# A change to a kernel

A Trainium2 kernel in raw Bass for eight cores. Each change is traced through the code before it is run; then its result is given, and at the end why.

## The inputs

The reference program's inputs, by name, type and shape, before any split over the cores:

~~~text
x: float32 [2, 256, 512]
ctx_4096: float32 [2, 512, 512]
L0_xattn_x1_scale: float32 [1]
L0_xattn_x1_zp: float32 [1]
L0_xattn_x2_scale: float32 [1]
L0_xattn_x2_zp: float32 [1]
L0_ffn_gate_w: float32 [1376, 512]
L0_ffn_up_w: float32 [1376, 512]
L0_ffn_down_w: float32 [512, 1376]
L0_ffn_gate_scale: float32 []
L0_ffn_up_scale: float32 []
L0_ffn_down_scale: float32 []
L1_xattn_Wq: float32 [512, 4096]
L1_xattn_Wk: float32 [512, 512]
L1_xattn_Wv: float32 [512, 512]
L1_xattn_Wo: float32 [4096, 512]
L1_ffn_gate_w: float32 [512, 8]
L1_ffn_expert_w: float32 [8, 512, 512]
L2_xattn_Wq: float32 [512, 4096]
L2_xattn_Wk: float32 [512, 1024]
L2_xattn_Wv: float32 [512, 1024]
L2_xattn_Wo: float32 [4096, 512]
L2_xattn_q_norm_w: float32 [128]
L2_xattn_k_norm_w: float32 [128]
L2_ffn_w1: int32 [5504, 64]
L2_ffn_s1: float32 [11008]
L2_ffn_w2: int32 [5504, 64]
L2_ffn_s2: float32 [11008]
L2_ffn_w3: int32 [5504, 64]
L2_ffn_s3: float32 [11008]
L3_xattn_Wq: float32 [512, 512]
L3_xattn_bq: float32 [512]
L3_xattn_Wk: float32 [512, 512]
L3_xattn_bk: float32 [512]
L3_ffn_router_weight: float32 [64, 512]
L3_ffn_router_bias: float32 [64]
L3_ffn_expert_bias: float32 [64, 512]
~~~

## The kernel

This version passes the check below. Parts that the changes do not touch are left out, as marked.

~~~python
from collections import Counter
from contextlib import ExitStack
import concourse.bass as bass
from concourse import mybir
F32 = mybir.dt.float32
F32R = mybir.dt.float32r
BF16 = mybir.dt.bfloat16
I32 = mybir.dt.int32
ALU = mybir.AluOpType
ACT = mybir.ActivationFunctionType
AX = mybir.AxisListType
CORES = 8
P = 128
B, SQ, D = 2, 256, 512
SC = 512
QUARTERS = CORES // B
OWN = SQ // QUARTERS
KT = D // P
TT = SQ // P
CT = SC // P
KV = SC + SQ
KVT = KV // P
HD = 128
HEADS = 32
KV_HEADS = {2: 4, 4: 8}
GROUPS = 8
PAIR = 2
INTER = 1376
IT = -(-INTER // P)
EXPERTS = 8
ROUTED = 64
GROUP = 64
HALF = GROUP // 2
HT = 12
ROUND = 1.5 * 2.0 ** 23
MID = 128.0
BIG = 3.0e38
MSB = (4, None, ALU.arith_shift_right)
LSB = (28, 28, ALU.logical_shift_left, ALU.arith_shift_right)
def tiles_of(block):
    return TT if block <= 4 else 1
def nibble_of(kind, column):
    return int((kind * HALF + column * INTER) % (2 * GROUP) >= GROUP)
def classes(kind, nibble):
    r = [x for x in range(4) if nibble_of(kind, x) == nibble]
    return slice(r[0], r[1] + 1, r[1] - r[0])
CHUNKS = [("w1", 0), ("w3", 0), ("w1", 1), ("w3", 1), ("w1", 2), ("w3", 2), *[("w2", k) for k in range(4)]]
BUFFERS = 3
SLOT = 2048
POOL_SHARE = {"w_gu": 0.75, "w_dn": 0, "w_o4": 0.5, "w_xk": 1}
def parts_of(n):
    return 3 if CHUNKS[n][0] == "w2" else 2
def scaled(n):
    return [("DM", n, i) for i in range(parts_of(n))]
def chunk_width(n):
    return 3 * D if CHUNKS[n][0] == "w2" else SLOT
def slot_of(load):
    return load[0]
def array_of(load):
    return load[1]
def width_of(load):
    return {"w_dn": D, "w_gu": SLOT // 2}.get(array_of(load), SLOT)
def piece(step):
    _, load, i, n = step
    size = width_of(load) // n
    share = POOL_SHARE.get(array_of(load), 0.625)
    return i * size, i * size + int(size * share), i * size + size
def lo_parts(step):
    lo, mid, hi = piece(step)
    return int(mid > lo) + int(mid < hi)
def split(load, n=1):
    return [(k, load, i, n) for i in range(n) for k in ("HI", "LO")]
def loaded(slot, array, row):
    load = (slot, array, row)
    return [("W", load), *split(load)]
def adds(step):
    k = step[0]
    if k == "W":
        return {"dma_" + slot_of(step[1]): 16}
    if k == "PK":
        return {f"dma_pk{step[1] % BUFFERS}": 16}
    if k == "SC":
        return {f"dma_scale{step[1] % 2}": 16}
    if k == "DS":
        return {"nib": 1}
    if k == "DM":
        return {"dq": 1}
    if k == "HI":
        return {"hi_" + slot_of(step[1]): 1}
    if k == "LO":
        return {"lo_" + slot_of(step[1]): lo_parts(step)}
    if k == "K":
        return {"g_full": 1, "g_done": 1, "hi": 1}
    if k == "KN":
        return {"g_full": 1, "g_done": 1, "k_sq": 1, "k_ln": 1, "k_r": 1}
    if k == "QT":
        return {"g_full": 1, "g_done": 1, "hi": 1, "q_sq": 1}
    if k == "QN":
        return {"g_full": 1, "g_done": 1, "q_ln": 1, "rq": 1}
    if k in ("V", "PV", "q"):
        return {"g_full": 1, "g_done": 1, "hi": 1}
    if k in ("Wo", "E", "gate", "qmm", "ck", "cq", "cpv", "rl", "rm", "fold4"):
        return {"g_full": 1, "g_done": 1}
    if k == "xnT":
        return {"t_full": 1, "t_done": 1, "hi": 1}
    if k in ("xqT", "xT", "ct", "rt"):
        return {"t_full": 1, "t_done": 1}
    if k == "S":
        return {"s_full": 1, "s_max": 1, "bias": 1}
    if k == "X":
        return {"exp": 1}
    if k == "R":
        return {"rinv": 1, "p_ready": 1}
    if k in ("T", "KT"):
        return {"t_full": 2, "t_done": 2, "hi": 2}
    if k == "GU":
        return {"g_full": 1, "g_done": 1, "silu": 1, "hi": 1, "inner": 1}
    if k == "GT":
        return {"i_full": 1, "silu": 1, "i_done": 1}
    if k == "D":
        return {"y_full": TT} if step[1] == IT - 1 else {"d_full": 1}
    if k == "D2":
        return {"d_full": 1}
    if k == "bn":
        return {"var": 1, "rstd": 1}
    if k == "xn":
        return {"xn": 1}
    return {}
class Counts:
    def __init__(self):
        self.value = Counter(g_done=2, t_done=2)
    def at(self, sem, more=0):
        return self.value[sem] + more
    def any(self, sem, more=0):
        return self.value[sem] + more > 0
    def even(self, sem, more=0):
        return (self.value[sem] + more) % 2
    def passed(self, step):
        self.value.update(adds(step))
def followed(block, jobs):
    out = []
    for tt in range(tiles_of(block)):
        out += [*jobs[tt], ("bn", block, tt)]
    return out + [("xn", block, tt) for tt in range(tiles_of(block))]
def turned(block):
    return [("xnT", tt) for tt in range(tiles_of(block))]
def start_steps():
    return [("start",), *followed(0, [[]] * TT), ("scale",), *[("xqT", tt) for tt in range(TT)], ("quantise",),
            *loaded("A", "w_gu", 0), ("sums",), *followed(1, [[("qmm", tt)] for tt in range(TT)]),
            ("W", ("dn0", "w_dn", 0)), ("W", ("B", "w_gu", 1))]
def ffn_steps():
    def gu(i):
        return [*loaded("AB"[i % 2], "w_gu", i)] if i < IT else []
    def dn(i):
        return [*loaded(f"dn{i % 2}", "w_dn", i)] if i < IT else []
    out = [("begin",), *turned(1), *split(("dn0", "w_dn", 0)), *split(("B", "w_gu", 1)), ("context",), ("GU", 0), *gu(2), *dn(1), ("W", ("C", "w_k2", 0))]
    beside = [*[[("lows", kt)] for kt in range(KT)], *[split(("C", "w_k2", 0), 4)[2 * i:2 * i + 2] for i in range(4)], [("gate_split",)]]
    for i in range(IT - 1):
        out += [("GU", i + 1), *gu(i + 3)]
        out += beside.pop(0) if beside else []
        if i + 1 == IT - 2:
            out += [*loaded("B", "w_v2", 0)]
        if i + 1 == IT - 1:
            out += [*loaded("A", "w_q2", 0)]
        out += [("D", i), *dn(i + 2)]
    return out + [("V", 0, 0), ("D", IT - 1), *followed(2, [[("Yadd", tt)] for tt in range(TT)])]
def attention1_steps():
    units = 8 * GROUPS
    per_kv = units // KV_HEADS[2]
    def brought(load, n):
        parts = split(load, n)
        return [[("W", load), *parts[0:2]], *[parts[i:i + 2] for i in range(2, 2 * n, 2)]]
    out = [("begin",), ("V", 1, 0), ("V", 2, 0), *turned(2), ("V", 3, 0), ("K", 0, 0), *[("V", m, 0) for m in range(CT, KVT)],
           *loaded("B", "w_o2", 0), ("K", 0, 1), ("q", 0, 0), ("q", 0, 1),
           ("S", 0), ("S", 1), ("X", 0), ("R", 0), ("X", 1), ("R", 1), ("K", 1, 0)]
    pieces = brought(("A", "w_q2", 1), 2)
    for u in range(units - 2):
        j, r = divmod(u, 8)
        more = j + 1 < GROUPS
        out += [("S", u + 2), ("T", u), ("X", u + 2)]
        if r == 0 and j:
            out += [("PV", 2 * j - 1)]
        if r == 1 and j:
            out += [("Wo", 2)]
        if r == 2 and j:
            out += [("Wo", 3)]
        if r == 3 and more:
            out += [("q", j + 1, 0)]
        if u % per_kv in (per_kv - 6, per_kv - 4) and per_kv < u < units - per_kv:
            out += [("K", u // per_kv + 1, (u % per_kv - per_kv + 6) // 2)]
        if u == 0:
            out += [("K", 1, 1)]
        if r == 5:
            out += [("PV", 2 * j)]
        if r == 6:
            out += [*([("q", j + 1, 1)] if more else []), ("Wo", 0)]
        if r == 7:
            out += [("Wo", 1)]
        if r == 2 and j:
            pieces = brought(("B", "w_o2", j), 4)
        if r == 6 and j + 2 < GROUPS:
            pieces = brought(("A", "w_q2", j + 2), 4)
        if r == 6 and j + 2 == GROUPS:
            pieces = brought(("A", "w_ex", 0), 4)
        out += [*(pieces.pop(0) if pieces else []), ("R", u + 2)]
    return out + [("W", ("B", "w_ex", 1)), ("W", ("A", "w_ex", 2)), ("T", units - 2), ("Wo", 0), ("T", units - 1), ("Wo", 1), ("PV", 2 * GROUPS - 1),
                  *followed(3, [[("Wo", 2)], [("Wo", 3)]])]
def experts_steps():
    loads = [("AB"[e % 2], "w_ex", e) for e in range(EXPERTS)] + [("A", "w_v4", 0)]
    keys = ("C", "w_k4", 0)
    out = [("begin",), *turned(3), *[("gate", tt) for tt in range(TT)], *split(loads[1])]
    for e in range(EXPERTS - 1):
        out += [("W", loads[n]) for n in (e + 3,) if n < len(loads)]
        out += [("E", e, tt) for tt in range(TT)] + split(loads[e + 2])
        out += [*([("W", keys)] if e == 0 else []), *(split(keys, 4)[2 * e - 2:2 * e] if e else [])]
    return out + followed(4, [[("E", EXPERTS - 1, tt)] for tt in range(TT)])
def attention2_steps():
    n_kv = KV_HEADS[4]
    half = n_kv // 2
    def queries(g):
        return ("B" if g == 0 else "A" if g % 2 else "Q", "w_q4", g)
    def of_queries(g):
        return [("W", queries(g))] if g < n_kv else []
    last_output = ("A", "w_o4", n_kv - 1)
    def of_output(g):
        return split(("B", "w_o4", g), 2) if g + 1 < n_kv else []
    def weights(slot, array, g):
        return [("W", (slot, array, g))] if g < n_kv else []
    def of(k, g):
        return [(k, g)] if g < n_kv else []
    def fill(g):
        if g >= half:
            return []
        return [("KN", m, 1) for m in range(2 * g + 2, 2 * g + 4)] if g < 2 else [("V", m, 1) for m in range(3 * g - 6, 3 * g - 3)]
    def scores(g):
        return [[[(k, u)] if g < n_kv else [] for k in "SXR"] for u in (2 * g, 2 * g + 1)]
    second_k = ("C", "w_k4", 1)
    (s0, x0, r0), (s1, x1, r1) = scores(0)
    out = [("begin",), ("KN", 0, 0), ("W", queries(0)), ("KN", 1, 0), *turned(4),
           ("KN", 2, 0), ("KN", 3, 0), *[("V", m, 0) for m in range(CT)], *[("KN", m, 0) for m in range(CT, KVT)],
           ("W", queries(1)), ("W", second_k), ("KT", 0), ("V", CT, 0), *split(second_k, 2), ("W", ("C", "w_v4", 1)), ("QT", 0), ("W", ("B", "w_o4", 0)),
           ("V", CT + 1, 0), ("W", queries(2)),
           ("QN", 0), *s0, *s1, *x0, *r0, *x1, *r1,
           ("KN", 0, 1), ("KT", 1), ("KN", 1, 1), ("QT", 1), ("W", queries(3))]
    second = split(("C", "w_v4", 1), 2)
    for g in range(n_kv):
        (s0, x0, r0), (s1, x1, r1) = scores(g + 1)
        extra = {half - 1: [[("PK", 0), ("SC", 0)], [("PK", 1)]],
                 half: [[("DS", 0)], [("SC", 1), ("PK", 2)]],
                 half + 1: [[("W", last_output), ("DS", 1), ("PK", 3)], []],
                 half + 2: [[("DS", 2), ("PK", 4)], []],
                 half + 3: [[("DS", 3), ("PK", 5)], []]}.get(g, [[], []])
        b = of_output(g)
        mid = {half + 1: [*scaled(0), ("SC", 2)], half + 2: [*scaled(1), ("SC", 3)], half + 3: split(last_output, 2)}.get(g, [])
        after = [*scaled(2), ("SC", 4)] if g == half + 3 else []
        out += [("T", 2 * g), *of("QN", g + 1), *s0, ("T", 2 * g + 1), *s1, *x0, *x1, *r0, *r1, *mid,
                *([("Wo", g - 1)] if g else []), *after, *of("KT", g + 2), *of("QT", g + 2), *of_queries(g + 4),
                *(second[2:] if g == 2 else []), *b[0:1], ("PV", g), *b[1:2],
                *extra[0], *fill(g), *b[2:], *(weights("B", "w_o4", g + 1) if g + 2 < n_kv else []), *(second[0:2] if g == 1 else []), *extra[1]]
    return out + [("Wo", n_kv - 1), *followed(5, [[("fold4",)]])]
def ffn2_steps():
    keys, queries, rows = ("B", "w_xk", 0), ("Q", "w_xq", 0), ("C", "ctx_rows", 0)
    def dequantised(n):
        return [("DS", n), *scaled(n)]
    out = [("begin",), ("W", keys), ("W", queries), *scaled(3), ("SC", 5), ("PK", 6), ("xT", 5), *split(keys, 2),
           *dequantised(4), ("SC", 6), ("PK", 7), *dequantised(5), ("SC", 7), ("PK", 8), ("GT", 0),
           *dequantised(6), ("SC", 8), ("PK", 9), *dequantised(7), ("SC", 9), ("GT", 1), ("W", rows),
           *dequantised(8), *dequantised(9), ("GT", 2), ("ck", 0), *[("D2", kind) for kind in range(4)]]
    return out + followed(6, [[("fold",)]]) + [("ck", 1), ("ck", 2)]
def cross_steps():
    return [("begin",), ("xT", 6), ("ck", 3), ("cq",), ("cs",), ("ct",), *followed(7, [[("cpv",)]])]
def router_steps():
    return [("begin",), ("xT", 7), ("rl",), ("choose",), ("rx",), ("rt",), ("rm",)]
def blocks_of_steps(blocks):
    return [start_steps(), ffn_steps(), attention1_steps(), experts_steps(), attention2_steps(), ffn2_steps(),
            cross_steps(), router_steps()][:blocks]
def build_program(nc, ins, out, blocks=8):
    ctx = ExitStack()
    with ctx:
        sems = {}
        def sem(name):
            if name not in sems:
                sems[name] = ctx.enter_context(nc.semaphore(name))
            return sems[name]
        def sb(scope, name, shape, dt=F32):
            return scope.enter_context(nc.sbuf_tensor(name, shape, dt))
        def pair(scope, name, shape):
            return (sb(scope, name + "_hi", shape, F32R), sb(scope, name + "_lo", shape, F32R))
        X = sb(ctx, "X", [P, TT, D])
        H = pair(ctx, "H", [P, KT, KV])
        raw = {s: sb(ctx, "raw_" + s, [P, SLOT]) for s in "AB"}
        w = {"B": pair(ctx, "w_B", [P, SLOT])}
        ident = sb(ctx, "ident", [P, P])
        both = sb(ctx, "both", [P, P])
        ones = sb(ctx, "ones", [P, 2])
        ones_bf = sb(ctx, "ones_bf", [P, P], BF16)
        neg_half = sb(ctx, "neg_half", [P, 8])
        small = sb(ctx, "small", [P, 7])
        moments = sb(ctx, "moments", [P, TT, 6])
        mean_var = sb(ctx, "mean_var", [P, TT, 2])
        var = sb(ctx, "var", [P, TT])
        rstd = sb(ctx, "rstd", [P, TT])
        qk_w = sb(ctx, "qk_w", [P, 3])
        eps = sb(ctx, "eps", [P, 1])
        gate_raw = sb(ctx, "gate_raw", [P, KT, EXPERTS])
        gate_w = pair(ctx, "gate_w", [P, KT, EXPERTS])
        top = sb(ctx, "top", [P, 4])
        nbias = sb(ctx, "nbias", [P, 4])
        rsum = sb(ctx, "rsum", [P, 4])
        rinv = sb(ctx, "rinv", [P, 4])
        with ExitStack() as scope:
            for s in "AC":
                w[s] = pair(scope, "w_" + s, [P, SLOT])
        with ExitStack() as scope:
            raw["Q"] = sb(scope, "raw_Q", [P, SLOT])
            dq4 = sb(scope, "dq4", [P, SLOT])
            dq1 = sb(scope, "dq1", [P, SLOT])
            dq2 = sb(scope, "dq2", [P, SLOT])
        with ExitStack() as scope:
            sb(scope, "under_ffn1", [P, 4 * SLOT])
            raw["C"] = sb(scope, "raw_C", [P, SLOT])
            xn = sb(scope, "xn", [P, TT, D])
            ctx_raw = sb(scope, "ctx_raw", [P, CT, D])
            ctxT_raw = sb(scope, "ctxT_raw", [P, KT, SC])
            ctx_q = sb(scope, "ctx_q", [P, CT, D], BF16)
            xq_T = sb(scope, "xq_T", [P, KT, TT * P], BF16)
            derived = sb(scope, "derived", [P, 8])
            cz = sb(scope, "cz", [P, D])
            row_bias = sb(scope, "row_bias", [P, TT])
            q_tmp = sb(scope, "q_tmp", [P, D])
            inner = [pair(scope, f"inner{i}", [P, TT * P]) for i in range(2)]
            gated = sb(scope, "gated", [P, TT * P])
            silu = sb(scope, "silu", [P, TT * P])
            for i in range(2):
                raw[f"dn{i}"] = sb(scope, f"raw_dn{i}", [P, D])
                w[f"dn{i}"] = pair(scope, f"w_dn{i}", [P, D])
        with ExitStack() as scope:
            sb(scope, "under_attention1", [P, 4 * SLOT])
            OX = pair(scope, "OX", [P, 2, PAIR * SQ])
            PT = [pair(scope, f"PT{i}", [P, KVT, PAIR * SQ]) for i in range(2)]
            VX = pair(scope, "VX", [P, KVT, D])
            KX = [pair(scope, f"KX{i}", [P, KV]) for i in range(2)]
            QX = pair(scope, "QX", [P, 2, PAIR * SQ])
            prob = [sb(scope, f"prob{i}", [P, KV]) for i in range(2)]
        with ExitStack() as scope:
            sb(scope, "under_experts", [P, 5 * SLOT + TT * D])
            WIDE = EXPERTS + 6
            padded = sb(scope, "padded", [P, TT, WIDE])
            top8 = sb(scope, "top8", [P, TT, 8])
            left = sb(scope, "left", [P, TT, WIDE])
            chosen = sb(scope, "chosen", [P, TT, EXPERTS])
            ntop = sb(scope, "ntop", [P, TT])
            e_exp = sb(scope, "e_exp", [P, TT, EXPERTS])
            e_sum = sb(scope, "e_sum", [P, TT])
            e_inv = sb(scope, "e_inv", [P, TT])
            e_w = sb(scope, "e_w", [P, TT, EXPERTS])
        OWN4 = 4 * OWN
        with ExitStack() as scope:
            sb(scope, "under_attention2", [P, 5 * SLOT])
            XO = sb(scope, "XO", [P, KT, OWN])
            sb(scope, "beside_XO", [P, KT, OWN])
            PT4 = pair(scope, "PT4", [P, KVT, OWN4])
            VX4_0 = pair(scope, "VX4_0", [P, KVT, D])
            k_nat = [sb(scope, f"k_nat{i}", [P, KVT, 4, HD]) for i in range(2)]
            VX4 = [VX4_0, pair(scope, "VX4_1", [P, KVT, D])]
            KX4 = pair(scope, "KX4", [P, KV])
            OX4 = sb(scope, "OX4", [P, 4, 2 * OWN], F32R)
            QX4 = pair(scope, "QX4", [P, OWN4])
            prob4 = [sb(scope, f"prob4{i}", [P, KV]) for i in range(2)]
            k_ss = [sb(scope, f"k_ss{i}", [P, 4]) for i in range(2)]
            k_r = [sb(scope, f"k_r{i}", [P, 4]) for i in range(2)]
            q_sq = sb(scope, "q_sq", [P, OWN4])
            qvar = sb(scope, "qvar", [P, 2])
            rq = [sb(scope, f"rq{i}", [P, 2]) for i in range(2)]
        with ExitStack() as scope:
            sb(scope, "under_ffn2", [P, 5 * SLOT + TT * D - D])
            dq6 = sb(scope, "dq6", [P, 3 * D])
            dq7 = sb(scope, "dq7", [P, 3 * D])
            pk = [sb(scope, f"pk{i}", [P, 3 * D], I32) for i in range(BUFFERS)]
            scales = [sb(scope, f"scale{i}", [P, SLOT]) for i in range(2)]
            dq3 = sb(scope, "dq3", [P, SLOT])
            dq9 = sb(scope, "dq9", [P, 3 * D])
            KC = sb(scope, "KC", [P, KT, SC])
            dq5 = sb(scope, "dq5", [P, SLOT])
            inT = sb(scope, "inT", [P, HT, 2 * OWN])
            XP = sb(scope, "XP", [P, KT, OWN])
            silu2 = [sb(scope, f"silu2{i}", [P, 4, OWN]) for i in range(2)]
            XC = sb(scope, "XC", [P, KT, OWN])
            QC = sb(scope, "QC", [P, KT, P])
            bias_c = sb(scope, "bias_c", [P, 2, KT])
            stat_c = sb(scope, "stat_c", [P, 4])
            prob_c = sb(scope, "prob_c", [P, SC])
            PC = sb(scope, "PC", [P, CT * P])
            XR = sb(scope, "XR", [P, KT * P])
            r_raw = sb(scope, "r_raw", [P, KT, ROUTED])
            r_bias = sb(scope, "r_bias", [P, ROUTED])
            eb_raw = sb(scope, "eb_raw", [ROUTED, D])
            r_log = sb(scope, "r_log", [P, ROUTED])
            r_exp = sb(scope, "r_exp", [P, ROUTED])
            r_sc = sb(scope, "r_sc", [P, ROUTED])
            r_left = sb(scope, "r_left", [P, ROUTED])
            r_dense = sb(scope, "r_dense", [P, ROUTED])
            r_top = sb(scope, "r_top", [P, 8])
            r_stat = sb(scope, "r_stat", [P, 5])
            r_T = sb(scope, "r_T", [ROUTED, P])
            dq = [raw["C"], dq1, dq2, dq3, dq4, dq5, dq6, dq7, raw["A"], dq9]
        acc4 = X[:, 1, :]
        banks = ctx.enter_context(nc.psum_tensor("banks", [P, 8, 512], F32))
        flat = banks[:, :, :].rearrange("p b n -> p (b n)")
        S = [flat[:, 1024 * i:1024 * i + KV] for i in range(2)]
        Y = [banks[:, i, :] for i in range(4)]
        T = [banks[:, 4 + i, :] for i in range(2)]
        G = [banks[:, 6 + i, :] for i in range(2)]
        GU2 = [[Y[2], Y[3]], [Y[0], Y[1]]]
        SPAN = {0: (0, SC), 1: (SC, KV)}
        def latents(h, kt, tt):
            return h[:, kt, SC + tt * P:SC + tt * P + P]
        def latents_all(h, tt):
            return h[:, :, SC + tt * P:SC + tt * P + P]
        def f32(ap):
            return ap.bitcast(F32)
        def hi_half(stacked):
            return stacked[:, :, 0:OWN]
        def lo_half(stacked):
            return stacked[:, :, OWN:2 * OWN]
        def both_halves(ap):
            return ap.rearrange("p k (s n) -> p k s n", s=2)
        def two_copies(ap):
            return ap.unsqueeze(1).to_broadcast([P, 2, OWN])
        def twice(ap):
            return ap.unsqueeze(2).to_broadcast([P, ap.shape[1], 2, OWN])
        small_names = {n: i for i, n in enumerate(("s1", "z1", "s2", "z2", "gate", "up", "down"))}
        def sc(name):
            i = small_names[name]
            return small[:, i:i + 1]
        def probs(block, u):
            return (prob if block == 2 else prob4)[u % 2]
        def turned_probs(block, u, part, half):
            if block == 2:
                return PT[u // 4 % 2][part][:, 3 * half:3 * half + 3, (u % 4) * P:(u % 4) * P + P]
            return PT4[part][:, 3 * half:3 * half + 3, (u % 2) * P:(u % 2) * P + P]
        def values(block, m, chunk, part):
            return (VX if block <= 2 else VX4[chunk])[part][:, m, :]
        def pairs_of(bank):
            return bank.rearrange("p (t w n) -> p t w n", w=2, n=OWN)
        def walk(c, do):
            for block, steps in enumerate(blocks_of_steps(blocks)):
                for s in steps:
                    do(s, block)
                    c.passed(s)
        block = ctx.enter_context(nc.Block())
        @block.sync
        def _(sp):
            c = Counts()
            def do(step, block):
                k = step[0]
                if k == "start":
                    sp.dma_start(small[:, :], ins["small"]).then_inc(sem("dma_small"), 16)
                    sp.dma_start(X[:, :, :], ins["x"].rearrange("(t p) d -> p t d", p=P)).then_inc(sem("dma_x"), 16)
# ... lines 460 to 464 left out
                elif k == "W":
# ... lines 466 to 473 left out
                    sp.dma_start(raw[slot][:, 0:n], ins[dram][i]).then_inc(sem("dma_" + slot), 16)
                elif k in ("PK", "SC"):
                    n = step[1]
                    which, ch = CHUNKS[n]
                    if n < (BUFFERS if k == "PK" else 2):
                        sp.wait_ge(sem("g_full"), c.at("g_full"))
                        sp.wait_ge(sem("t_full"), c.at("t_full"))
                    elif k == "PK":
                        sp.wait_ge(sem("nib"), c.at("nib"))
                    else:
                        sp.wait_ge(sem("dq"), c.at("dq"))
                    if k == "PK":
                        m = 3 * D if which == "w2" else SLOT // 2
                        sp.dma_start(pk[n % BUFFERS][:, 0:m], ins["packed_" + which][ch]).then_inc(sem(f"dma_pk{n % BUFFERS}"), 16)
# ... lines 488 to 501 left out
        def _(pe):
            c = Counts()
            def mm3(o, a, b, start, stop):
                nc.tensor.matmul(o, a[0], b[0], start=start, stop=False)
                nc.tensor.matmul(o, a[0], b[1], start=False, stop=False)
                return nc.tensor.matmul(o, a[1], b[0], start=False, stop=stop)
            def stacked2(o, a, b, start, stop):
                nc.tensor.matmul(o, a, b[0], start=start, stop=False)
                return nc.tensor.matmul(o, a, b[1], start=False, stop=stop)
            def folded(o, a):
                return nc.tensor.matmul(o, a, both[:, 0:OWN], start=True, stop=True)
            keys_done, queries_done = {}, {}
            keys_turned, turned_at, heads_out, dequantised, landed = {}, {}, {}, {}, {}
            def over(pair_, f):
                return tuple(f(t) for t in pair_)
            def bank_g():
                pe.wait_ge(sem("g_done"), c.at("g_done", -1))
                return G[c.even("g_full")]
            def bank_t(more=0):
                pe.wait_ge(sem("t_done"), c.at("t_done", more - 1))
                return T[c.even("t_full", more)]
            def weights(slot):
                pe.wait_ge(sem("lo_" + slot), c.at("lo_" + slot))
                return w[slot]
            def do(step, block):
# ... lines 527 to 535 left out
                    m.then_inc(sem("t_full"), 1)
# ... lines 537 to 553 left out
                elif k == "GU":
                    i = step[1]
                    w_ = weights("AB"[i % 2])
                    if i == 0:
                        pe.wait_ge(sem("t_done"), c.at("t_done"))
                    g = bank_g()
                    for which in range(2):
                        for kt in range(KT):
                            at = kt * 2 * P + which * P
                            m = mm3(g[:, which * SQ:which * SQ + SQ], over(w_, lambda t: t[:, at:at + P]),
                                    over(H, lambda h: h[:, kt, SC:KV]), kt == 0, kt == KT - 1)
                    m.then_inc(sem("g_full"), 1)
                elif k == "D":
                    i = step[1]
                    w_ = weights(f"dn{i % 2}")
                    pe.wait_ge(sem("inner"), c.at("inner", 0 if i == IT - 1 else -1))
                    for tt in range(TT):
# ... lines 571 to 576 left out
                elif k in ("V", "KN"):
                    _, m_, chunk = step
                    w_ = weights("C" if k == "KN" or chunk else "B" if block <= 2 else "A")
                    if m_ == 0:
                        pe.wait_ge(sem("ctx_lo"), KT)
# ... lines 582 to 590 left out
                elif k == "K":
                    _, g_, n = step
                    w_ = weights("C")
                    lo, hi = SPAN[n]
                    if n == 1 and g_ == 0:
# ... lines 596 to 612 left out
                        m.then_inc(sem("t_full"), 1)
                elif k == "q":
                    _, j, half = step
                    w_ = weights("A")
                    g = bank_g()
                    queries_done[half] = c.at("g_done", 1)
                    for h in range(2):
                        for kt in range(KT):
                            at = kt * D + (2 * half + h) * HD
                            m = mm3(g[:, h * SQ:h * SQ + SQ], over(w_, lambda t: t[:, at:at + HD]),
                                    over(H, lambda t: t[:, kt, SC:KV]), kt == 0, kt == KT - 1)
                    m.then_inc(sem("g_full"), 1)
                elif k == "W":
                    landed[step[1][1:]] = c.at("dma_" + step[1][0], 16)
                elif k == "QT":
                    g_ = step[1]
                    slot = "B" if g_ == 0 else "A" if g_ % 2 else "Q"
# ... lines 630 to 637 left out
                    m.then_inc(sem("g_full"), 1)
                elif k == "QN":
                    pe.wait_ge(sem("q_sq"), c.at("q_sq"))
                    g = bank_g()
# ... lines 642 to 664 left out
                elif k == "T":
# ... lines 666 to 670 left out
                    for half in range(2):
# ... lines 672 to 675 left out
                        m.then_inc(sem("t_full"), 1)
                elif k == "PV":
                    n = step[1]
                    pe.wait_ge(sem("t_done"), turned_at[4 * n + 3 if block == 2 else 2 * n + 1])
# ... lines 680 to 688 left out
                    m.then_inc(sem("g_full"), 1)
                elif k == "Wo" and block == 2:
                    half, tt = divmod(step[1], 2)
                    w_ = weights("B")
                    if tt == 0:
                        pe.wait_ge(sem("g_done"), heads_out[0])
# ... lines 695 to 699 left out
                    m.then_inc(sem("g_full"), 1)
                elif k == "Wo":
                    w_ = weights("A" if step[1] == KV_HEADS[4] - 1 else "B")
                    pe.wait_ge(sem("g_done"), heads_out[0])
                    g = bank_g()
# ... lines 705 to 724 left out
                elif k == "E":
                    _, e, tt = step
                    w_ = weights("AB"[e % 2])
                    g = bank_g()
                    for kt in range(KT):
# ... lines 730 to 755 left out
                elif k == "ck":
                    dt = step[1]
                    w_ = weights("B")
                    g = bank_g()
                    for kt in range(KT):
                        m = mm3(g, over(w_, lambda t: t[:, kt * D + dt * P:kt * D + dt * P + P]),
                                over(H, lambda h: h[:, kt, 0:SC]), kt == 0, kt == KT - 1)
                    m.then_inc(sem("g_full"), 1)
                elif k == "cq":
# ... lines 765 to 782 left out
                    m.then_inc(sem("t_full"), 1)
# ... lines 784 to 800 left out
                    nc.tensor.transpose(t[0:ROUTED, 0:P], r_dense[:, :], ident[:, :]).then_inc(sem("t_full"), 1)
# ... lines 802 to 806 left out
            def units_ahead(block, u, units):
                if block == 2:
                    return min(1, units - 1 - u)
                return 1 - u % 2
            walk(c, do)
        @block.scalar
        def _(act):
            c = Counts()
            copy = nc.scalar.activation
            def do(step, block):
# ... lines 817 to 819 left out
                elif k == "scale":
                    act.wait_ge(sem("derived"), 1)
                    act.wait_ge(sem("dma_ctx"), 16)
                    for kt in range(CT):
                        copy(ctx_raw[:, kt, :], ctx_raw[:, kt, :], ACT.Identity, bias=sc("z2"), scale=derived[:, 1:2])\
                            .then_inc(sem("scaled"), 1)
                elif k == "xqT":
                    tt = step[1]
                    act.wait_ge(sem("t_full"), c.at("t_full", 1))
                    copy(xq_T[:, :, tt * P:tt * P + P], T[c.even("t_full")].rearrange("p (k n) -> p k n", k=KT), ACT.Copy)\
                        .then_inc(sem("t_done"), 1)
                elif k == "context":
                    act.wait_ge(sem("dma_ctxT"), 16)
                    for kt in range(KT):
                        copy(H[0][:, kt, 0:SC], ctxT_raw[:, kt, :], ACT.Copy).then_inc(sem("ctx_hi"), 1)
                elif k == "begin":
                    if block == 5:
# ... lines 837 to 851 left out
                    act.wait_ge(sem("t_full"), c.at("t_full", 1))
# ... lines 853 to 860 left out
                    act.wait_ge(sem("t_full"), c.at("t_full", 1))
# ... lines 862 to 895 left out
                elif k == "KT":
                    for half in range(2):
                        act.wait_ge(sem("t_full"), c.at("t_full", half + 1))
                        at = slice(3 * P * half, 3 * P * half + 3 * P)
                        copy(KX4[0][:, at], T[c.even("t_full", half)][:, 0:3 * P], ACT.Copy, scale=qk_w[:, 2:3]).then_inc(sem("hi"), 1)
                elif k == "QN":
                    act.wait_ge(sem("g_done"), c.at("g_done", 1))
                    copy(qvar[:, :], qvar[:, :], ACT.Ln).then_inc(sem("q_ln"), 1)
                    act.wait_ge(sem("q_ln"), c.at("q_ln", 1))
                    copy(rq[step[1] % 2][:, :], qvar[:, :], ACT.Exp, scale=-0.5).then_inc(sem("rq"), 1)
                elif k == "q":
                    act.wait_ge(sem("g_full"), c.at("g_full", 1))
                    copy(QX[0][:, step[2], :], G[c.even("g_full")], ACT.Copy, scale=HD ** -0.5).then_inc(sem("hi"), 1)
                elif k == "QT":
                    act.wait_ge(sem("g_full"), c.at("g_full", 1))
                    g = G[c.even("g_full")][:, 0:OWN4]
# ... lines 912 to 921 left out
                elif k == "T":
                    u = step[1]
                    for half in range(2):
                        act.wait_ge(sem("t_full"), c.at("t_full", half + 1))
                        src = T[c.even("t_full", half)][:, 0:3 * P].rearrange("p (k n) -> p k n", k=3)
                        copy(turned_probs(block, u, 0, half), src, ACT.Copy).then_inc(sem("hi"), 1)
                elif k == "PV":
                    act.wait_ge(sem("g_full"), c.at("g_full", 1))
                    g = G[c.even("g_full")]
# ... lines 931 to 944 left out
                    act.wait_ge(sem("t_full"), c.at("t_full", 1))
                    copy(PC[:, :], T[c.even("t_full")], ACT.Copy).then_inc(sem("t_done"), 1)
# ... lines 947 to 950 left out
                    act.wait_ge(sem("t_full"), c.at("t_full", 1))
                    copy(r_T[:, :], T[c.even("t_full")][0:ROUTED, 0:P], ACT.Copy).then_inc(sem("t_done"), 1)
            walk(c, do)
        @block.vector
        def _(dve):
# ... lines 956 to 958 left out
            def chain(instruction):
                chained[0] += 1
                instruction.then_inc(sem("dve"), 1)
                dve.wait_ge(sem("dve"), chained[0])
            ts, tt_, stt = nc.vector.tensor_scalar, nc.vector.tensor_tensor, nc.vector.scalar_tensor_tensor
            def split_lo(dst, src, hi_, done, more=1):
                dve.wait_ge(sem("hi"), c.at("hi", more))
                tt_(dst, src, f32(hi_), ALU.subtract).then_inc(sem(done), 1)
            def rounded(dst, src, last):
                chain(ts(src, src, 0.0, 255.0, ALU.max, ALU.min))
                last(ts(dst, src, ROUND, ROUND + MID, ALU.add, ALU.subtract))
            def do(step, block):
                k = step[0]
                if k == "start":
# ... lines 973 to 975 left out
                    d = derived
                    nc.vector.reciprocal(d[:, 0:1], sc("s1"))
                    nc.vector.reciprocal(d[:, 1:2], sc("s2"))
                    ts(d[:, 2:3], sc("z1"), -1.0, MID, ALU.mult, ALU.add)
                    ts(d[:, 3:4], sc("z2"), -1.0, MID, ALU.mult, ALU.add)
                    chain(tt_(d[:, 4:5], sc("s1"), sc("s2"), ALU.mult))
                    stt(d[:, 5:6], d[:, 2:3], float(SC), d[:, 3:4], ALU.mult, ALU.mult).then_inc(sem("derived"), 1)
                    dve.wait_ge(sem("derived"), 1)
                elif k == "bn":
# ... lines 985 to 1008 left out
                elif k == "quantise":
                    for kt in range(CT):
                        dve.wait_ge(sem("scaled"), kt + 1)
                        rounded(ctx_q[:, kt, :], ctx_raw[:, kt, :], lambda i_: i_.then_inc(sem("cq"), 1))
                elif k == "begin":
# ... lines 1014 to 1071 left out
                elif k == "q":
                    half = step[2]
                    dve.wait_ge(sem("hi"), c.at("hi", 1))
                    stt(QX[1][:, half, :], G[c.even("g_full")], HD ** -0.5, f32(QX[0][:, half, :]), ALU.mult, ALU.subtract)\
                        .then_inc(sem("g_done"), 1)
                elif k == "QT":
                    dve.wait_ge(sem("q_sq"), c.at("q_sq", 1))
                    stt(QX4[1][:, :], G[c.even("g_full")][:, 0:OWN4], HD ** -0.5, f32(QX4[0][:, :]), ALU.mult, ALU.subtract)\
                        .then_inc(sem("g_done"), 1)
                elif k == "QN":
                    dve.wait_ge(sem("g_full"), c.at("g_full", 1))
                    ts(qvar[:, :], G[c.even("g_full")][:, 0:2], 1.0 / HD, 1e-6, ALU.mult, ALU.add).then_inc(sem("g_done"), 1)
# ... lines 1084 to 1100 left out
                elif k == "T":
                    u = step[1]
                    for half in range(2):
                        src = T[c.even("t_full", half)][:, 0:3 * P].rearrange("p (k n) -> p k n", k=3)
                        hi_, lo_ = (turned_probs(block, u, part, half) for part in range(2))
                        split_lo(lo_, src, hi_, "t_done", more=half + 1)
                elif k == "PV":
                    g = G[c.even("g_full")]
                    if block == 2:
                        hi_, lo_ = (t[:, step[1] % 2, :] for t in OX)
                        split_lo(lo_, g, hi_, "g_done")
                    else:
                        split_lo(lo_half(OX4), g[:, 0:OWN4].rearrange("p (h n) -> p h n", n=OWN), hi_half(OX4), "g_done")
                elif k == "Wo" and block == 2:
                    tt = step[1] % 2
                    dve.wait_ge(sem("g_full"), c.at("g_full", 1))
                    dve.wait_ge(sem("g_done"), c.at("g_done"))
                    tt_(X[:, tt, :], G[c.even("g_full")], X[:, tt, :], ALU.add).then_inc(sem("g_done"), 1)
                elif k == "Wo":
                    dve.wait_ge(sem("g_full"), c.at("g_full", 1))
                    if step[1] == 0:
# ... lines 1122 to 1155 left out
                elif k == "E":
# ... lines 1157 to 1159 left out
                    stt(X[:, tt, :], G[c.even("g_full")], e_w[:, tt, e:e + 1], X[:, tt, :], ALU.mult, ALU.add)\
                        .then_inc(sem("g_done"), 1)
                elif k == "DS":
                    n = step[1]
                    if n == 0:
# ... lines 1165 to 1167 left out
                    else:
                        dve.wait_ge(sem("g_full"), c.at("g_full"))
                        dve.wait_ge(sem("t_full"), c.at("t_full"))
                    dve.wait_ge(sem(f"dma_pk{n % BUFFERS}"), brought["PK", n])
                    numbers = dq[n][:, 0:chunk_width(n)].bitcast(I32)
                    for nibble, shift in enumerate((MSB, LSB)):
                        if CHUNKS[n][0] == "w2":
                            r = classes(CHUNKS[n][1], nibble)
                            src, dst = (t.rearrange("p (m r d) -> p m r d", m=3, r=4)[:, :, r, :] for t in (pk[n % BUFFERS][:, :], numbers))
                        else:
                            src = pk[n % BUFFERS][:, 0:SLOT // 2].rearrange("p (t h) -> p t h", t=2)
                            dst = numbers.rearrange("p (t b h) -> p t b h", t=2, b=2)[:, :, nibble, :]
                        i_ = ts(dst, src, *shift)
                    i_.then_inc(sem("nib"), 1)
                elif k == "DM":
# ... lines 1183 to 1185 left out
                    dve.wait_ge(sem("nib"), c.at("nib"))
                    dve.wait_ge(sem(f"dma_scale{n % 2}"), brought["SC", n])
                    tt_(dq[n][:, at], dq[n][:, at].bitcast(I32), scales[n % 2][:, at], ALU.mult).then_inc(sem("dq"), 1)
                elif k in ("PK", "SC"):
                    dma = f"dma_pk{step[1] % BUFFERS}" if k == "PK" else f"dma_scale{step[1] % 2}"
                    brought[step] = c.at(dma, 16)
                elif k == "ck":
# ... lines 1193 to 1233 left out
        def _(pool):
            c = Counts()
            def hi_part(dst, src):
                return nc.gpsimd.tensor_scalar(dst, src, 1.0, 1.0, ALU.mult, ALU.mult)
            def lo_part(dst, src, hi_):
                return nc.gpsimd.tensor_tensor(dst, src, f32(hi_), ALU.subtract)
            def split(parts, src, own, done):
                hi_part(parts[0], src).then_inc(sem(own), 1)
                split_count[0] += 1
                pool.wait_ge(sem(own), split_count[0])
                lo_part(parts[1], src, parts[0]).then_inc(sem(done), 1)
            split_count = [0]
            def do(step, block):
                k = step[0]
                if k == "start":
# ... lines 1249 to 1253 left out
                    pool.wait_ge(sem("blank"), 1)
                    nc.gpsimd.affine_select(out=ident[:, :], in_=ident[:, :], compare_op=ALU.not_equal, fill=1.0, base=0,
                                            pattern=[[-1, P]], channel_multiplier=1).then_inc(sem("const"), 1)
                    pool.wait_ge(sem("const"), 1)
# ... lines 1258 to 1265 left out
                elif k == "lows":
                    kt = step[1]
                    pool.wait_ge(sem("ctx_hi"), kt + 1)
                    lo_part(H[1][:, kt, 0:SC], ctxT_raw[:, kt, :], H[0][:, kt, 0:SC]).then_inc(sem("ctx_lo"), 1)
                elif k == "gate_split":
                    pool.wait_ge(sem("dma_gate"), 16)
                    split((gate_w[0][:, :, :], gate_w[1][:, :, :]), gate_raw[:, :, :], "pool", "gate_split")
                elif k == "LO":
                    slot, (at, end, _) = slot_of(step[1]), piece(step)
# ... lines 1275 to 1288 left out
def kernel(**inputs):
# ... lines 1290 to 1294 left out
    def tiled(w):
        return w.reshape(-1, P, w.shape[-1]).transpose(1, 0, 2).reshape(P, -1)
    def columns(w, n):
        return np.stack([tiled(w[:, at:at + n]) for at in range(0, w.shape[1], n)])
    def padded_rows(w, n):
        return np.concatenate([w, np.zeros((n - w.shape[0], *w.shape[1:]), w.dtype)])
# ... lines 1301 to 1306 left out
    def packed_up(i):
        p = padded_rows(v[f"L2_ffn_w{i}"].reshape(INTER, 2, 2, GROUP), INTER + 1)[real]
        return p.transpose(2, 3, 1, 0).reshape(P, 2, 3, D).transpose(2, 0, 1, 3).reshape(3, P, -1)
    def scales_up(i):
        s = padded_rows(v[f"L2_ffn_s{i}"].reshape(INTER, 2, 2, 2), INTER + 1)[real]
        s = np.repeat(s.transpose(2, 1, 3, 0).reshape(2, KT, -1), GROUP, axis=0)
        return s.reshape(P, KT, 3, D).transpose(2, 0, 1, 3).reshape(3, P, -1)
# ... lines 1314 to 1316 left out
    def kinds(a, at, end):
        a = np.concatenate([a.reshape(-1), np.zeros(1, a.dtype)])[np.where(inside, at, end)]
        return a.reshape(4, 3, P, D).transpose(0, 2, 1, 3).reshape(4, P, -1)
# ... lines 1320 to 1345 left out
    for b in range(B):
        c4 = v["ctx_4096"][b]
        by_batch.append({"ctx": np.ascontiguousarray(c4), "ctx_rows": np.ascontiguousarray(tiled(c4)[None]),
                         "ctxT": np.ascontiguousarray(c4.T.reshape(KT, P, SC).transpose(1, 0, 2))})
    for core in range(CORES):
        b, quarter = divmod(core, QUARTERS)
# ... lines 1352 to 1354 left out
    ins = {k[3:]: nc.dram_tensor(k, a.shape, _mybir.dt.from_np(a.dtype), kind="ExternalInput").ap() for k, a in in_maps[0].items()}
    out = nc.dram_tensor("out", (OWN, D), F32, kind="ExternalOutput").ap()
# ... lines 1357 to 1360 left out
~~~

## The check

Each version is built for the chip and then run in the instruction-level simulator with its race detector on. The run must end, and the outputs must be finite and agree with the reference within bounds. A version can fail by a data race, a semaphore race, a deadlock, NaN or inf, wrong values, a read of memory that it has not written, or a refusal by the build. The simulator fills memory that was never written with NaN and refuses most reads of bytes that still belong to an earlier tile.

## Change 1, to the kernel above

~~~diff
--- before.py
+++ after.py
@@ -253,10 +253,10 @@
         b = of_output(g)
         mid = {half + 1: [*scaled(0), ("SC", 2)], half + 2: [*scaled(1), ("SC", 3)], half + 3: split(last_output, 2)}.get(g, [])
         after = [*scaled(2), ("SC", 4)] if g == half + 3 else []
-        out += [("T", 2 * g), *of("QN", g + 1), *s0, ("T", 2 * g + 1), *s1, *x0, *x1, *r0, *r1, *mid,
-                *([("Wo", g - 1)] if g else []), *after, *of("KT", g + 2), *of("QT", g + 2), *of_queries(g + 4),
-                *(second[2:] if g == 2 else []), *b[0:1], ("PV", g), *b[1:2],
-                *extra[0], *fill(g), *b[2:], *(weights("B", "w_o4", g + 1) if g + 2 < n_kv else []), *(second[0:2] if g == 1 else []), *extra[1]]
+        out += [("T", 2 * g), *of("QN", g + 1), *s0, ("T", 2 * g + 1), *s1, *x0, *x1, *r0, *r1,
+                *([("Wo", g - 1)] if g else []), *of("KT", g + 2), *b, *(weights("B", "w_o4", g + 1) if g + 2 < n_kv else []), *extra[0],
+                *of("QT", g + 2), *of_queries(g + 4), *mid, *after,
+                *(second[2:] if g == 2 else []), ("PV", g), *fill(g), *(second[0:2] if g == 1 else []), *extra[1]]
     return out + [("Wo", n_kv - 1), *followed(5, [[("fold4",)]])]
 def ffn2_steps():
     keys, queries, rows = ("B", "w_xk", 0), ("Q", "w_xq", 0), ("C", "ctx_rows", 0)
~~~

### Trace

1. Hunks in order, all in the group loop of `attention2_steps` (`n_kv` = 8, `half` = 4).
   - `*mid` moves from before `("Wo", g - 1)` to after `of_queries`. It holds DM steps (`dq`, `scales`), SC loads and the split of `last_output` into w_A.
   - `*after` moves behind QT.
   - All of `b` (the split of the w_o4 row in raw_B) and the next `w_o4` load move before QT and PV.
   - `*extra[0]` (PK, SC, DS, and at g = 5 the load of `last_output`) moves from behind `("PV", g)` to before QT and PV.
   - QT and the query loads move behind these, and `*fill(g)` stays behind PV.

2. Moving `b`. At g = 0 the order is T, QN, S, X, R, KT 2, split of ("B","w_o4",0), W of row 1, QT 2, PV 0. PE reads w_B only in `Wo` here, and `("Wo", g - 1)` still precedes `b`. W of row g+1 still follows all parts of `b` for row g. The W waits are in omitted lines 466 to 473. The printed order of raw_B use (split, then reload) is kept, so this place shows no fault.

3. Moving DM. At g = 5 the order is now DS 1, PK 3, then DM 0 and SC 2. DM 0 waits `nib` at 2 instead of 1, both from DS on the same vector queue. PK 3 reuses pk0, which DS 0 read, and it waits `nib` >= 2. SC 2 waits `dq` at 2, after both DM 0 parts that read scale0. At g = 6 and 7 the same pattern holds. The counters agree on every engine because all walk one list.

4. Where do pk and scales lie? The scopes alias, so offsets are counted in fp32 columns from their common base.
   - attention2: 5*2048 = 10240. XO and beside_XO are 4*64 = 256 each, giving 10752. The PT4 pair is 2*6*256 = 3072, giving 13824. The VX4_0 pair is 2*6*512 = 6144, so VX4_0 is 13824 to 19968 with hi ending at 16896. k_nat0 starts at 19968.
   - ffn2: 10240 + 1024 - 512 = 10752. dq6 and dq7 take 1536 each, giving 13824. pk0 is 13824 to 15360, pk1 reaches 16896 and pk2 18432. scale0 is 18432 to 20480.
   
   So pk0 is exactly tiles m = 0 to 2 of VX4_0 hi, and scale0 covers the last three tiles of VX4_0 lo plus the start of k_nat0.

5. Who still reads VX4_0 when PK 0 is issued? `values` selects `VX4[chunk]`, and each chunk is 512 columns, four heads of 128. Heads 0 to 3 therefore use VX4_0, consistent with the chunk 1 values being filled by `fill(2)` and `fill(3)`. The last reader is PV 3. The PV operand lines 680 to 688 are omitted, but the head count and chunk width leave no other home for head 3's values.

6. Is PK 0 ordered behind PV 3? `extra` at `half - 1` = 3 is `[("PK", 0), ("SC", 0)]`. The new order at g = 3 is ... Wo 2, KT 5, split, W row 4, PK 0, SC 0, QT 5, W queries 7, PV 3. For n < BUFFERS the sync engine does `sp.wait_ge(sem("g_full"), c.at("g_full"))` and the same for `t_full`. Let N be the `g_full` count after Wo 2 (KT adds no `g_full`). PK 0 waits N. QT 5 then makes N+1 and PV 3 N+2. Before the change PV preceded PK 0, so its wait included PV's increment. Now nothing in the wait covers PV 3. The DMA writing pk0 and the matmuls of PV 3 reading VX4_0 hi are unordered. SC 0 has the same wait and hits VX4_0 lo.

7. Could another wait close it? PV waits `t_done` from `turned_at`, which neither delays the DMA nor makes it follow PV. A wait on PE for pk0 would only put the DMA first, still a conflict. The skill page on DMA says DMA engines do not wait on semaphores: any semaphore wait that holds a DMA back happens on the issuing sequencer before dispatch. The suspicion stands. PK 1 sits in `extra[1]`, behind PV 3, and is covered.

8. Remaining place: W of ("A","w_o4",7) is in `extra[0]` at g = 5, now before QT 7. Queries 7 were loaded into raw_A (odd g gives "A"), and QT 7 is to consume them. The reload now precedes its reader in the list. Its wait lies in omitted lines, but no count taken at that point can include QT 7. This is a second conflict of the same kind, met later. DS 0 at g = 4 writes raw_C, whose last split (w_v4 row 1) ends at g = 2, so it is clean.

9. Weighing: the g = 3 conflict comes first and exists on every schedule, because the wait count omits PV 3. Overwritten values would also give wrong numbers, but the race detector should report the unordered accesses first. The forecast is a data race between the PK 0 or SC 0 load and PV 3's reads of VX4_0.

Verdict before the run: it fails with a data race (chance of passing: 3 in 100).

### Result

The version failed with a data race.

~~~text
RaceCondition: Single-core race (core 0)
WRITE(pk0) without proper synchronization with prior op READ(VX4_0_hi) which is PE instruction #2988, but this WRITE is only synchronized with PE instructions through #2970. The current op is SDMA packets on HWDGE queue of SP (qSPDynamicHW) engines 0,1,2,3,4,5,6,7,8,9,10,11,12,13,14,15 (#70 on engine 0).
Prior Instruction I-4005 :  PE Matmult out=[dt.float32@banks_set+3584:[[4096, 128], [1, 256]]] in=[dt.float32r@PT4_lo_set:[[1536, 128], [1, 256]], dt.float32r@VX4_0_hi_set+384:[[3072, 128], [1, 128]]] start_tensor_calc=False stop_tensor_calc=False tile_size=(128, 128) tile_position=(0, 0) 
Current Instruction I-193 :  SP DMACopy wait:S[t_full]>=166 out=[dt.int32@pk0_set:[[1536, 128], [1, 1024]]] in=[dt.int32@in_packed_w1_set:[[1024, 128], [1, 1024]]] queue=qSPDynamicHW mode=Copy oob_is_err=True cce_op=AluOpType.bypass single_packet=False ant_dge_precooked=True  update:S[dma_pk0]+=16
~~~

## Trying a fix

Step 6 found this: the message's `WRITE(pk0)` is PK 0, ordered only through PE instruction #2970, while #2988 is a PV 3 matmul reading `VX4_0_hi` at +384. All of `*extra[0]` must follow `("PV", g)`; that also returns step 8's load of `last_output` behind QT 7.

~~~diff
--- before.py
+++ after.py
@@ -255,7 +255,7 @@
         after = [*scaled(2), ("SC", 4)] if g == half + 3 else []
         out += [("T", 2 * g), *of("QN", g + 1), *s0, ("T", 2 * g + 1), *s1, *x0, *x1, *r0, *r1,
-                *([("Wo", g - 1)] if g else []), *of("KT", g + 2), *b, *(weights("B", "w_o4", g + 1) if g + 2 < n_kv else []), *extra[0],
+                *([("Wo", g - 1)] if g else []), *of("KT", g + 2), *b, *(weights("B", "w_o4", g + 1) if g + 2 < n_kv else []),
                 *of("QT", g + 2), *of_queries(g + 4), *mid, *after,
-                *(second[2:] if g == 2 else []), ("PV", g), *fill(g), *(second[0:2] if g == 1 else []), *extra[1]]
+                *(second[2:] if g == 2 else []), ("PV", g), *extra[0], *fill(g), *(second[0:2] if g == 1 else []), *extra[1]]
     return out + [("Wo", n_kv - 1), *followed(5, [[("fold4",)]])]
 def ffn2_steps():
~~~

PK 0 and SC 0 again wait for a `g_full` count that includes PV 3, and the load of `last_output` follows QT 7. DM n still precedes DS n + 1 in the list, as in the passing kernel, so no new buffer order arises there. The early split of w_o4 and the later `*mid` and `*after` remain. Their waits lie partly in left-out lines, which is the main risk; the order of PE steps returns to the passing one. Chance of passing: 88 in 100.

The patched version passed the check.

The pass confirms that moving these steps behind PV ends the reported race. It was not run on a chip. The patch cures the fault but adds more order than needed: "All of `*extra[0]` must follow" holds for PK 0 and SC 0; the load of `last_output` has to follow QT 7, not PV 5. By the printed lines it does not hold for PK 3 to PK 5 or the DS steps, whose early place is given up. The forecast's "returns" is wrong: change 1 never altered the order of Wo, KT, QT and PV. No hunk was tested alone.

## Why change 1 failed

The deciding rule comes from the code: PK 0 and SC 0 wait for counts that cover only steps earlier in the walked list. Before change 1, `("PV", g)` stood ahead of `*extra[0]`, so the same wait included PV 3. A chip is exposed too, because the DMA and PE run independently and the Trainium skill's page on DMA orders them only by semaphore. Wrong values on a chip were not run.

The trace in hindsight. Step 6 decided it. Step 4's addresses recount correctly, though PK 0 itself fills 1024 of pk0's 1536 columns, which is tiles m = 0 and 1 of `VX4_0` hi.

Step 5 inferred head 3's operand behind left-out lines, and the message settles it with `+384`. SC 0 over `VX4_0` lo is not named by the message; by its wait and address it is likely a race as well.

Step 8's second fault, the load of `last_output` into raw_A before QT 7, rests partly on left-out waits and was not run to a report. The patched version does not have it: at g = 5 the load stands behind QT 7 and PV 5.

To carry over. When a step is moved in a list from which semaphore counts are derived, recount what its wait now covers, and compare that with the last reader and the last writer of every buffer aliasing its destination, under whatever name that buffer has in an earlier scope.
